# A change to a kernel

A Trainium2 kernel in raw Bass. Each change is traced through the code before it is run; then its result is given, and at the end why.

## The inputs

From the reference program:

~~~python
kernel_name = 'mk_vit_tower_cls_d2_tok_img768_r4_31c7b2'
~~~

The reference program's inputs, by name, type and shape:

~~~text
x: float32 [32, 3, 128, 128]
cls_tok: float32 [1, 1, 192]
L0_tok_a1_n1g: float32 [147]
L0_tok_a1_n1b: float32 [147]
L0_tok_a1_kqvw: float32 [147, 192]
L0_tok_a1_kqvb: float32 [192]
L0_tok_a1_projw: float32 [64, 64]
L0_tok_a1_projb: float32 [64]
L0_tok_a1_n2g: float32 [64]
L0_tok_a1_n2b: float32 [64]
L0_tok_a1_w1: float32 [64, 64]
L0_tok_a1_b1: float32 [64]
L0_tok_a1_w2: float32 [64, 64]
L0_tok_a1_b2: float32 [64]
L0_tok_a1_w: float32 [32, 64]
L0_tok_a2_n1g: float32 [576]
L0_tok_a2_n1b: float32 [576]
L0_tok_a2_kqvw: float32 [576, 192]
L0_tok_a2_kqvb: float32 [192]
L0_tok_a2_projw: float32 [64, 64]
L0_tok_a2_projb: float32 [64]
L0_tok_a2_n2g: float32 [64]
L0_tok_a2_n2b: float32 [64]
L0_tok_a2_w1: float32 [64, 64]
L0_tok_a2_b1: float32 [64]
L0_tok_a2_w2: float32 [64, 64]
L0_tok_a2_b2: float32 [64]
L0_tok_a2_w: float32 [32, 64]
L0_tok_proj_w: float32 [576, 192]
L0_tok_proj_b: float32 [192]
L0_attn_QW_w: float32 [192, 192]
L0_attn_QW_b: float32 [192]
L0_attn_KW_w: float32 [192, 192]
L0_attn_KW_b: float32 [192]
L0_attn_VW_w: float32 [192, 192]
L0_attn_VW_b: float32 [192]
L0_attn_OW_w: float32 [192, 192]
L0_attn_OW_b: float32 [192]
L0_ffn_ln1_g: float32 [192]
L0_ffn_ln1_b: float32 [192]
L0_ffn_qkv_w: float32 [576, 192]
L0_ffn_proj_w: float32 [192, 192]
L0_ffn_proj_b: float32 [192]
L0_ffn_ln2_g: float32 [192]
L0_ffn_ln2_b: float32 [192]
L0_ffn_gate_w: float32 [8, 192]
L0_ffn_gate_b: float32 [8]
L0_ffn_w1: float32 [8, 768, 192]
L0_ffn_b1: float32 [8, 768]
L0_ffn_w2: float32 [8, 192, 768]
L0_ffn_b2: float32 [8, 192]
L1_attn_A_w1: float32 [192, 384]
L1_attn_A_b1: float32 [384]
L1_attn_A_w2: float32 [384, 16]
L1_attn_A_b2: float32 [16]
L1_attn_B_w1: float32 [192, 384]
L1_attn_B_b1: float32 [384]
L1_attn_B_w2: float32 [384, 16]
L1_attn_B_b2: float32 [16]
L1_attn_C_w1: float32 [192, 384]
L1_attn_C_b1: float32 [384]
L1_attn_C_w2: float32 [384, 16]
L1_attn_C_b2: float32 [16]
L1_attn_d_w1: float32 [192, 192]
L1_attn_d_b1: float32 [192]
L1_attn_d_w2: float32 [192, 192]
L1_attn_d_b2: float32 [192]
L1_attn_D_param: float32 [192]
L1_attn_log_dt: float32 [192]
L1_ffn_Wg: float32 [8, 192]
L1_ffn_bg: float32 [8]
L1_ffn_W1: float32 [8, 469, 192]
L1_ffn_W2: float32 [8, 469, 192]
L1_ffn_W3: float32 [8, 192, 469]
~~~

## The kernel

This version passes the check below. Parts that the changes do not touch are left out, as marked.

~~~python
from contextlib import ExitStack
import concourse.bass as bass
from concourse import mybir
from concourse.alu_op_type import AluOpType as ALU
ACT = mybir.ActivationFunctionType
F32 = mybir.dt.float32
I32, U32 = mybir.dt.int32, mybir.dt.uint32
AX_X = mybir.AxisListType.X
PARTS = 128
BANK = 512
IMAGES, CHANNELS, SIDE = 32, 3, 128
EMB, FEATS = 64, 32
# ... lines 13 to 15 left out
def spread(ap, axis, n):
    shape = list(ap.shape)
    return ap.unsqueeze(axis).broadcast_to(shape[:axis] + [n] + shape[axis:])
def wait(eng, sem, n):
    if not isinstance(n, int) or n > 0:
        eng.wait_ge(sem, n)
# ... lines 22 to 24 left out
    def sbuf(self, name, shape, dtype=F32):
        return self.ctx.enter_context(self.nc.sbuf_tensor(f"{self.name}_{name}", shape, dtype))
# ... lines 27 to 33 left out
    nc.gpsimd.affine_select(out=ident[:], in_=ident[:], compare_op=ALU.not_equal, fill=1.0, base=0,
                            pattern=[[-1, PARTS]], channel_multiplier=1).then_inc(done, 1)
# ... lines 36 to 64 left out
def performer(nc, name, src, dst, w, first, image=None):
    quads = 2 if first else 1
    tiles = 4 * quads
    steps = IMAGES if first else IMAGES // 2
# ... lines 69 to 72 left out
    rem = dim - 126
    taps = 9
    early = 1 if first else 2
    COLS = 256
    with ExitStack() as ctx:
        st = Stage(nc, ctx, name)
        ps = st.psum()
        ident = st.sbuf("ident", [PARTS, PARTS])
        W = st.sbuf("W", [PARTS, len(ktiles), COLS])
        Wrem = st.sbuf("Wrem", [PARTS, 4, COLS]) if first else None
        projw1 = st.sbuf("projw1", [EMB + 1, EMB + 1])
        w1 = st.sbuf("w1", [PARTS, PARTS])
        w2 = st.sbuf("w2", [PARTS, PARTS])
        b1 = st.sbuf("b1", [PARTS, 1])
        b2 = st.sbuf("b2", [PARTS, EMB])
        projb = st.sbuf("projb", [PARTS, EMB])
        mask = st.sbuf("mask", [PARTS, 4])
        mhalf = st.sbuf("mhalf", [PARTS, 8])
        epst = st.sbuf("eps", [PARTS, 8])
        X = [st.sbuf(f"X{p}", [PARTS, 21, 35] if first else [PARTS, 4, dim]) for p in range(2)]
# ... lines 93 to 99 left out
                sp.sem_inc(s["load"], 1)
                wait(sp, s["tail"], 2 * (i - 1))
            sp.sem_inc(s["load"], 1)
# ... lines 103 to 255 left out
        hT = st.sbuf("hT", [PARTS, quads if first else nkt, BANK])
        RQ = st.sbuf("RQ", [PARTS, BANK])
        sq = st.sbuf("sq", [PARTS, tiles, 2, EMB])
        xd = st.sbuf("xd", [PARTS, tiles, 2])
        v1 = st.sbuf("v1", [PARTS, tiles, EMB + 1])
        z = st.sbuf("z", [PARTS, 2, tiles, FEATS])
        kpq = st.sbuf("kpq", [PARTS, 2, tiles, FEATS])
        kvT = st.sbuf("kvT", [EMB + 1, 4, FEATS])
        BD = st.sbuf("BD", [PARTS, 4, EMB + 1])
        den = st.sbuf("den", [PARTS, tiles])
        rden = st.sbuf("rden", [PARTS, tiles])
        vp = st.sbuf("vp", [PARTS, tiles, EMB])
        y = st.sbuf("y", [PARTS, tiles, EMB])
        yb = st.sbuf("yb", [PARTS, tiles, EMB])
        stats2 = st.sbuf("stats2", [PARTS, tiles, 6])
        mv2 = st.sbuf("mv2", [PARTS, tiles, 2])
        rstd2 = st.sbuf("rstd2", [PARTS, tiles])
        yn = st.sbuf("yn", [PARTS, tiles, EMB])
        yT = st.sbuf("yT", [PARTS, tiles // 2, PARTS])
        G = st.sbuf("G", [PARTS, tiles // 2, PARTS])
        O = [st.sbuf(f"O{p}", [PARTS, tiles, EMB]) for p in range(2)]
        BDz = st.sbuf("BDz", [IMAGES, 33 * EMB])
        half = tiles // 2 * PARTS
# ... lines 279 to 282 left out
        def bank(b, n=BANK):
            return ps[:, b * BANK:b * BANK + n]
        TB = (0, 1) if first else (4, 5, 0, 4, 5)
        KQ = [ps[:, (2 + 2 * q) * BANK:(4 + 2 * q) * BANK].rearrange("p (t c) -> p t c", c=COLS) for q in range(quads)]
        KV, KP = ps[0:EMB + 1, 6 * BANK:6 * BANK + own * FEATS], ps[:, 6 * BANK + 64:6 * BANK + 64 + EMB + 1]
        NUM = [ps[:, 6 * BANK + 192:6 * BANK + 192 + 4 * (EMB + 1)].rearrange("p (t c) -> p t c", c=EMB + 1),
               ps[:, 7 * BANK:7 * BANK + 4 * (EMB + 1)].rearrange("p (t c) -> p t c", c=EMB + 1)]
# ... lines 290 to 293 left out
        def live(i):
            return 0 <= i < steps if isinstance(i, int) else True
        def schedule(eng, body):
            for t in range(6):
                body(t, t % 2)
            with eng.Fori(6, steps, 2) as t:
                body(t, 0)
                body(t + 1, 1)
            for t in range(steps, steps + 4):
                body(t, t % 2)
# ... lines 304 to 314 left out
            def store(i, p):
                sp.wait_ge(s["fin"], i + 1)
                sp.sem_inc(s["load"], 1)
                if first:
                    for ob in range(4):
                        sp.dma_start(dram(dst, i * pic + (33 + 1 + 8 * ob) * EMB, [(33 * EMB, 32), (1, 8 * EMB)]),
                                     O[p][32 * ob:32 * ob + 32, :, :]).then_inc(s["out%d" % p], 16)
                else:
                    for im in range(2):
                        for tl in range(2):
                            sp.dma_start(dram(dst, (2 * i + im) * pic + (17 * (1 + 8 * tl) + 1) * EMB,
                                              [(17 * EMB, 8), (EMB, 16), (1, EMB)]), O[p][:, 2 * im + tl, :]).then_inc(s["out%d" % p], 16)
# ... lines 327 to 346 left out
            def inverse_root(i, aggr, eps, done, mvt, out):
                pool.wait_ge(s[aggr], tiles * (i + 1))
                nc.gpsimd.tensor_tensor(out[:], mvt[:, :, 1], epst[:, 0:tiles], ALU.add).then_inc(s[eps], 1)
                pool.wait_ge(s[eps], i + 1)
                nc.gpsimd.tensor_tensor(out[:], out[:], mhalf[:, 0:tiles], ALU.pow).then_inc(s[done], 1)
# ... lines 352 to 361 left out
                    nc.gpsimd.tensor_tensor(yb[:], y[:], spread(b2[:], 1, tiles), ALU.add).then_inc(s["yb"], 1)
# ... lines 363 to 368 left out
                        nc.gpsimd.tensor_tensor(out, tail, spread(spread(mv[:, :, 0], 2, 3), 3, 7), ALU.subtract).then_inc(s["tail"], 1)
                        pool.wait_ge(s["tail"], 2 * t + 1)
                        nc.gpsimd.tensor_tensor(hR[:, :, 0:rem], hR[:, :, 0:rem], spread(rstd[:], 2, rem), ALU.mult).then_inc(s["tail"], 1)
# ... lines 372 to 385 left out
            def aggregate(i):
                for j in range(tiles):
                    nc.vector.bn_aggr(mv[:, j, :], stats[:, j, :, :].rearrange("p a b -> p (a b)")).then_inc(s["aggr"], 1)
# ... lines 389 to 395 left out
            def exponent(i, q):
                tl = slice(4 * q, 4 * q + 4)
                dve.wait_ge(s["sq"], quads * i + q + 1)
                nc.vector.reduce_sum(xd[:, tl, :], sq[:, tl, :, :], axis=AX_X).then_inc(s["xd"], 1)
                dve.wait_ge(s["xd"], quads * i + q + 1)
                wait(dve, s["exp"], i)
                dve.wait_ge(s["v"], quads * i + q + 1)
                nc.vector.tensor_tensor(z[:, :, tl, :].rearrange("p a t f -> p t a f"), KQ[q][:, :, 3 * EMB:COLS].rearrange("p t (a f) -> p t a f", a=2),
                                        spread(xd[:, tl, :], 3, FEATS), ALU.subtract).then_inc(s["z"], 1)
# ... lines 405 to 411 left out
                    nc.vector.tensor_scalar(den[:, 4 * q:4 * q + 4], NUM[q][:, :, EMB], 1e-8 * FEATS, None, ALU.add).then_inc(s["den"], 1)
# ... lines 413 to 425 left out
            def aggregate2(i):
                for j in range(tiles):
                    nc.vector.bn_aggr(mv2[:, j, :], stats2[:, j, :]).then_inc(s["aggr2"], 1)
            def normalise2(i):
                dve.wait_ge(s["rstd2"], i + 1)
                wait(dve, s["yt"], i)
                for j in range(tiles):
                    last = nc.vector.tensor_scalar(yn[:, j, :], y[:, j, :], mv2[:, j, 0:1], rstd2[:, j:j + 1], ALU.subtract, ALU.mult)
                last.then_inc(s["norm2"], 1)
            def finish(i, p):
                dve.wait_ge(s["m2"], i + 1)
                dve.wait_ge(s["yb"], i + 1)
                wait(dve, s["out%d" % p], twice(16 * out_dmas, i - 2, p))
                nc.vector.tensor_tensor(O[p][:].rearrange("p t e -> p (t e)"), bank(1, half), yb[:].rearrange("p t e -> p (t e)"),
                                        ALU.add).then_inc(s["fin"], 1)
# ... lines 441 to 448 left out
                    dve.wait_ge(s["stat2"], tiles * (l + 1))
                    dve.sem_inc(s["gate"], 1)
# ... lines 451 to 454 left out
                    dve.wait_ge(s["stat"], tiles * (t + 1))
                    dve.sem_inc(s["gate"], 1)
# ... lines 457 to 467 left out
        def _(act):
            def body(t, p):
# ... lines 470 to 482 left out
                def squares(q):
                    tl = slice(4 * q, 4 * q + 4)
                    act.wait_ge(s["kq"], quads * m + q + 1)
                    wait(act, s["xd"], quads * m)
                    nc.scalar.activation(sq[:, tl, :, :].rearrange("p t a e -> p t (a e)"), KQ[q][:, :, 0:2 * EMB], ACT.Square,
                                         scale=0.5 ** 0.5).then_inc(s["sq"], 1)
                    wait(act, s["kv"], m)
                    wait(act, s["vp"], m)
                    if isinstance(m, int) and m == 0:
                        act.wait_ge(s["ones"], 1)
                    nc.scalar.copy(v1[:, tl, 0:EMB], KQ[q][:, :, 2 * EMB:3 * EMB]).then_inc(s["v"], 1)
                if live(m) and quads == 2:
                    squares(0)
                if live(k):
                    act.wait_ge(s["kv"], k + 1)
                    kv = KV.rearrange("p (i f) -> p i f", f=FEATS)
# ... lines 499 to 512 left out
        def _(pe):
# ... lines 514 to 541 left out
            cuts = [[(0, 0), (0, 1), (0, 2), (0, 3)], [(1, 0), (1, 1)], [(1, 2)], [(1, 3)]] if quads == 2 else \
# ... lines 543 to 562 left out
            def body(t, p):
# ... lines 564 to 587 left out
                    nc.tensor.matmul(KP, kvT[:].rearrange("p r f -> p (r f)"), projw1[:], start=True, stop=True).then_inc(s["kp"], 1)
# ... lines 589 to 604 left out
                    nc.tensor.matmul(bank(0, half), w1[:], yT[:].rearrange("p t c -> p (t c)"), start=True, stop=True).then_inc(s["m1"], 1)
# ... lines 606 to 614 left out
                if live(l):
                    pe.wait_ge(s["gelu"], l + 1)
                    wait(pe, s["fin"], l)
                    for j in range(tiles // 2):
                        last = nc.tensor.matmul(bank(1)[:, PARTS * j:PARTS * j + PARTS], G[:, j, :], w2[:], start=True, stop=True)
                    last.then_inc(s["m2"], 1)
            schedule(pe, body)
def patches(nc, name, image, rows_c, dst, w):
    quads, tiles, steps = 2, 8, IMAGES
    KERN, MAIN, REM, SLOT = 147, 126, 21, 32
    COLS = 256
# ... lines 626 to 629 left out
    half = tiles // 2 * PARTS
    with ExitStack() as ctx:
        st = Stage(nc, ctx, name)
        ps = st.psum()
        ident = st.sbuf("ident", [PARTS, PARTS])
        W = st.sbuf("W", [PARTS, COLS])
        Wrem = st.sbuf("Wrem", [PARTS, COLS])
        projw1 = st.sbuf("projw1", [EMB + 1, EMB + 1])
        w1 = st.sbuf("w1", [PARTS, PARTS])
        w2 = st.sbuf("w2", [PARTS, PARTS])
        b1 = st.sbuf("b1", [PARTS, 1])
        b2 = st.sbuf("b2", [PARTS, EMB])
# ... lines 642 to 650 stand in the diff
        SPANS = ((2, 33), (0, 35), (0, 35), (0, 34))
        def copy(eng, i, p):
            eng.dma_start(dram(rows_c, i * IMG + 2 * LINE, [(SIDE, CHANNELS), (LINE, SIDE), (1, SIDE)]),
                          dram(image, i * (CHANNELS * SIDE * SIDE), [(SIDE * SIDE, CHANNELS), (SIDE, SIDE), (1, SIDE)])).then_inc(s["copied%d" % p], 16)
        def load(eng, i, p):
            wait(eng, s["norm"], i - 1)
            eng.sem_inc(s["load"], 1)
            eng.wait_ge(s["copied%d" % p], twice(16, i, p))
            eng.sem_inc(s["load"], 1)
            for ob, (x0, n) in enumerate(SPANS):
                eng.dma_start(X[p][32 * ob:32 * ob + 32, :, x0:x0 + n],
                              dram(rows_c, i * IMG + 32 * ob - 2 + x0, [(4 * LINE, 32), (SIDE, 21), (1, n)])).then_inc(s["x_in%d" % p], 16)
        with ExitStack() as ctx2:
            s2 = Stage(nc, ctx2, name + "_prep")
            s_w, s_v, s_id, s_ready, s_small, s_clear, s_mask, s_raw, s_gain, s_mean, s_wide, s_kq, s_kqs, s_feat, s_wb, s_b1, s_row, s_gb, s_pad = (
                s2.sem(n) for n in ("w", "v", "id", "ready", "small", "clear", "mask", "raw", "gain", "mean", "wide", "kq", "kqs", "feat", "wb", "b1", "row", "gb", "pad"))
            gb = s2.sbuf("gb", [2, KERN])
            gbp = s2.sbuf("gbp", [2, MAIN + PARTS])
# ... lines 669 to 791 left out
            def _(pe):
# ... lines 793 to 799 left out
                rem, main = ps[:, 0:3 * EMB], ps[0:MAIN, BANK:BANK + 3 * EMB]
# ... lines 801 to 812 left out
                nc.tensor.transpose(ps[:, 4 * BANK:4 * BANK + PARTS], Wrem[:, 0:2 * EMB], ident[:]).then_inc(s_kq, 1)
                pe.wait_ge(s_wb, 1)
                for n, rows in enumerate((MAIN, PARTS)):
                    pe.wait_ge(s_kqs, n + 1)
                    nc.tensor.matmul(ps[0:rows, (5 + n) * BANK:(5 + n) * BANK + 2 * FEATS], WT[:, n, 0:rows], WB[:], start=True, stop=True).then_inc(s_feat, 1)
                pe.wait_ge(s_small, 1)
                nc.tensor.matmul(ps[:, 7 * BANK:7 * BANK + 1], w1[:], n2b[:, 0:1], start=True, stop=True).then_inc(s_b1, 1)
                pe.wait_ge(s_row, 1)
                nc.tensor.matmul(ps[0:EMB + 1, 7 * BANK + PARTS:7 * BANK + PARTS + EMB], pbcol[:], projw1[0:EMB, 0:EMB], start=True, stop=True).then_inc(s_b1, 1)
                pe.wait_ge(s_mask, 3)
                pe.wait_ge(s_row, 3)
                nc.tensor.matmul(ps[:, 7 * BANK + 2 * PARTS:7 * BANK + 3 * PARTS], C64[:], w1[:], start=True, stop=True).then_inc(s_b1, 1)
        H = st.sbuf("H", [PARTS, tiles, MAIN])
        R = st.sbuf("R", [PARTS, tiles, SLOT])
        stats = st.sbuf("stats", [PARTS, tiles, 6])
        mv = st.sbuf("mv", [PARTS, tiles, 2])
        rstd = st.sbuf("rstd", [PARTS, tiles])
        hT = st.sbuf("hT", [PARTS, quads, BANK])
        RQ = st.sbuf("RQ", [PARTS, BANK])
        sq = st.sbuf("sq", [PARTS, tiles, 2, EMB])
        xd = st.sbuf("xd", [PARTS, tiles, 2])
        v1 = [st.sbuf(f"v1{p}", [PARTS, tiles, EMB + 1]) for p in range(2)]
# ... lines 835 to 841 stand in the diff
        yb = st.sbuf("yb", [PARTS, tiles, EMB])
        stats2 = st.sbuf("stats2", [PARTS, tiles, 6])
        mv2 = st.sbuf("mv2", [PARTS, tiles, 2])
        rstd2 = st.sbuf("rstd2", [PARTS, tiles])
        yn = st.sbuf("yn", [PARTS, tiles, EMB])
        yT = st.sbuf("yT", [PARTS, tiles // 2, PARTS])
        G = st.sbuf("G", [PARTS, tiles // 2, PARTS])
        O = [st.sbuf(f"O{p}", [PARTS, tiles, EMB]) for p in range(2)]
        BDz = st.sbuf("BDz", [IMAGES, 33 * EMB])
        def bank(b, n=BANK):
            return ps[:, b * BANK:b * BANK + n]
        KQ = [ps[:, (2 + 2 * q) * BANK:(4 + 2 * q) * BANK].rearrange("p (t c) -> p t c", c=COLS) for q in range(quads)]
# ... lines 854 to 875 stand in the diff
            pic = 33 * 33 * EMB
            def border():
                sp.wait_ge(s["zero"], 1)
                sp.dma_start(dram(dst, 0, [(pic, IMAGES), (1, 33 * EMB)]), BDz[:]).then_inc(s["border"], 16)
                sp.dma_start(dram(dst, 33 * EMB, [(pic, IMAGES), (33 * EMB, 32), (1, EMB)]),
                             BDz[:, 0:32 * EMB].rearrange("p (a b) -> p a b", b=EMB)).then_inc(s["border"], 16)
            def store(i, p):
                sp.wait_ge(s["fin"], i + 1)
                sp.sem_inc(s["load"], 1)
                for ob in range(4):
                    sp.dma_start(dram(dst, i * pic + (33 + 1 + 8 * ob) * EMB, [(33 * EMB, 32), (1, 8 * EMB)]),
                                 O[p][32 * ob:32 * ob + 32, :, :]).then_inc(s["out%d" % p], 16)
            def body(t, p):
                if live(t + 1) and not (isinstance(t, int) and t < EARLY - 1):
                    copy(sp, t + 1, 1 - p)
                if live(t) and not (isinstance(t, int) and t < EARLY):
# ... lines 892 to 900 stand in the diff
        @block.gpsimd
        def _(pool):
            nc.gpsimd.memset(R[:], 0.0).then_inc(s["ones"], 1)
            for p in range(2):
                nc.gpsimd.memset(v1[p][:, :, EMB:EMB + 1], 1.0).then_inc(s["ones"], 1)
# ... lines 906 to 911 stand in the diff
                pool.wait_ge(s[eps], i + 1)
# ... lines 913 to 957 stand in the diff
                    nc.vector.tensor_scalar(den[:, b, :], NUM[b][:, :, EMB], 1e-8 * FEATS, None, ALU.add).then_inc(s["den"], 1)
                dve.wait_ge(s["den"], 2 * (i + 1))
# ... lines 960 to 973 stand in the diff
                dve.wait_ge(s["rstd2"], i + 1)
                wait(dve, s["yt"], i)
                nc.vector.tensor_tensor(yn[:], y[:], spread(rstd2[:], 2, EMB), ALU.mult).then_inc(s["norm2"], 1)
            def finish(i, p):
                dve.wait_ge(s["m2"], i + 1)
                dve.wait_ge(s["yb"], i + 1)
                wait(dve, s["out%d" % p], twice(16 * OUT_DMAS, i - 2, p))
# ... lines 981 to 1160 stand in the diff
def project(nc, src, dst, w, b, cls):
    steps, dim, taps = IMAGES // 2, 576, 9
    ktiles = [(128 * k, 128) for k in range(4)] + [(512, 65)]
    with ExitStack() as ctx:
        st = Stage(nc, ctx, "proj")
        ps = st.psum()
        ident = st.sbuf("ident", [PARTS, PARTS])
        W = st.sbuf("W", [PARTS, 5, DIM])
        DEPTH = 4
        X = [st.sbuf(f"X{p}", [PARTS, dim + 1]) for p in range(DEPTH)]
        XT = st.sbuf("XT", [PARTS, 5, PARTS])
        O = [st.sbuf(f"O{p}", [PARTS, DIM]) for p in range(2)]
        s_w, s_id, s_ones, s_cls = st.sem("w"), st.sem("id"), st.sem("ones"), st.sem("cls")
# ... lines 1174 to 1178 left out
        def _(sp):
            sp.dma_start(dram(dst, 0, [(SEQ * DIM, IMAGES), (1, DIM)]), dram(cls, 0, [(0, IMAGES), (1, DIM)])).then_inc(s_cls, 16)
            for odd in range(2):
                p0, count = EMB * odd, taps // 2 + 1 - odd
                sp.dma_start(W[p0:p0 + EMB, 0:count, :], dram(w, odd * DIM, [(taps * DIM, EMB), (2 * DIM, count), (1, DIM)])).then_inc(s_w, 16)
            sp.dma_start(W[EMB:EMB + 1, 4, :], dram(b, 0, [(DIM, 1), (1, DIM)])).then_inc(s_w, 16)
            def load(i):
# ... lines 1186 to 1252 left out
HEADS = 12
def attention(nc, name, src, raw, rows, known, stats, w, second):
    HG = 6
    with ExitStack() as ctx:
        st = Stage(nc, ctx, name)
        ident = st.sbuf("ident", [PARTS, PARTS])
        WT = st.sbuf("WT", [HALF + 1, 2, 4, DIM])
        mask = st.sbuf("mask", [HALF, HG])
# ... lines 1261 to 1266 left out
        with ExitStack() as ctx2:
# ... lines 1268 to 1277 left out
            COLS, NCH, WB = 416, 5, 4
# ... lines 1279 to 1301 left out
            def _(pool):
# ... lines 1303 to 1305 left out
                nc.gpsimd.affine_select(out=mask[:], in_=mask[:], compare_op=ALU.is_ge, fill=0.0, base=0,
                                        pattern=[[-16, HG]], channel_multiplier=1).then_inc(s_mask, 1)
                pool.wait_ge(s_mask, 2)
                nc.gpsimd.affine_select(out=mask[:], in_=mask[:], compare_op=ALU.is_ge, fill=0.0, base=15,
                                        pattern=[[16, HG]], channel_multiplier=-1).then_inc(s_mask, 1)
# ... lines 1311 to 1385 left out
        with ExitStack() as ctx2:
            s2 = Stage(nc, ctx2, name + "_images")
            ps = s2.psum()
            PAIRS, MAIN, SLOTS = IMAGES // 2, SEQ - 1, HEADS
# ... lines 1390 to 1560 left out
STATE = 16
# ... lines 1562 to 1565 left out
    def __init__(self, nc, st, ps, src, rows, xT, ident, xn, affine=None, raw=None, known=None):
        self.nc, self.ps, self.src, self.rows, self.xT, self.ident, self.xn = nc, ps, src, rows, xT, ident, xn
# ... lines 1568 to 1574 left out
        self.loaded, self.gains, self.ident_done, self.consts, self.stat, self.moment, self.root, self.normed, self.in_psum, self.turned = (
            st.sem("norm_" + n) for n in ("loaded", "gains", "ident", "consts", "stat", "moment", "root", "normed", "in_psum", "turned"))
# ... lines 1577 to 1626 left out
    def copy(self, act):
        if self.affine:
            act.wait_ge(self.gains, 64)
        for n in range(self.COPIES):
            g, kb = n // 2, n % 2
            act.wait_ge(self.in_psum, n + 1)
            out = self.xT[0:HALF, kb, self.PER * TILE * g:self.PER * TILE * (g + 1)]
            got = self.ps[0:HALF, (1 + n % self.BANKS) * BANK:(1 + n % self.BANKS) * BANK + self.PER * TILE]
            if self.affine:
                self.nc.scalar.activation(out, got, ACT.Identity, scale=self.gb[:, 0, kb:kb + 1], bias=self.gb[:, 1, kb:kb + 1]).then_inc(self.turned, 1)
            else:
                self.nc.scalar.copy(out, got).then_inc(self.turned, 1)
def state_space(nc, name, rows, known, stats, gains, bandc, w):
# ... lines 1640 to 1643 left out
    COLS = IMAGES * SPAN
    HCOLS = COLS // 2
    NCH = DIM // 8
# ... lines 1647 to 1653 left out
    with ExitStack() as ctx:
        st = Stage(nc, ctx, name)
        ident = st.sbuf("ident", [PARTS, PARTS])
# ... lines 1657 to 1661 left out
        yT = st.sbuf("yT", [HALF, 2, TOKENS])
# ... lines 1663 to 1841 left out
        with ExitStack() as ctx2:
# ... lines 1843 to 1845 left out
            X = [s2.sbuf(f"X{p}", [PARTS, HCOLS]) for p in range(2)]
# ... lines 1847 to 1964 left out
    cut = hidden if gated else 384
# ... lines 1966 to 1969 left out
        st = Stage(nc, ctx, name)
# ... lines 1971 to 1974 left out
        ident = st.sbuf("ident", [PARTS, PARTS])
# ... lines 1976 to 2279 left out
            def live(i):
                return 0 <= i < ntiles if isinstance(i, int) else True
            def schedule(eng, body):
                for t in range(RING):
                    body(t, t)
                with eng.Fori(RING, ntiles - RING + 1, RING) as t:
                    for n in range(RING):
                        body(t + n, n)
                for t in range(ntiles, ntiles + 2):
                    body(t, t % RING)
# ... lines 2290 to 2437 left out
                def finish(k, n):
                    p = n % 2
                    if not gated:
                        e = expert(dve, k)
                    dve.wait_ge(s_l2, k + 1)
                    if not isinstance(k, int) or k >= 2:
                        dve.wait_ge(s_out[p], 16 * (k // 2) if isinstance(k, int) else (k - p) * 8)
                    if gated:
                        nc.vector.tensor_tensor(Y[p][:], made(p), X[n][:, DIM:2 * DIM], ALU.add).then_inc(s_y, 1)
                    else:
                        nc.vector.tensor_tensor(Y[p][:], made(p), B2[:, bass.ds(e, 1), :].rearrange("p a c -> p (a c)"), ALU.add).then_inc(s_y, 1)
# ... lines 2449 to 2514 left out
    first = {"w": {c: (a["L0_attn_" + c.upper() + "W_w"], 0) for c in "qkvo"}, "b": {c: a["L0_attn_" + c.upper() + "W_b"] for c in "qkvo"}}
# ... lines 2516 to 2550 left out
~~~

## The check

Each version is built for the chip and then run in the instruction-level simulator with its race detector on. The run must end, and the outputs must be finite and agree with the reference within bounds. A version can fail by a data race, a semaphore race, a deadlock, NaN or inf, wrong values, a read of memory that it has not written, or a refusal by the build. The simulator fills memory that was never written with NaN and refuses most reads of bytes that still belong to an earlier tile.

## Change 1, to the kernel above

~~~diff
--- before.py
+++ after.py
@@ -642,9 +642,10 @@
         mhalf = st.sbuf("mhalf", [PARTS, 8])
         epst = st.sbuf("eps", [PARTS, 8])
         X = [st.sbuf(f"X{p}", [PARTS, 21, 35]) for p in range(2)]
-        names = ("x_in0", "x_in1", "out0", "out1", "border", "stat", "aggr", "eps1", "rstd1", "norm", "trans", "tback", "rem", "kq", "sq", "v", "xd", "z", "exp",
-                 "kv", "kvs", "qt", "rq", "kp", "kps", "num", "den", "rden", "ymul", "y", "yb", "stat2", "aggr2",
-                 "eps2", "rstd2", "norm2", "yt", "yts", "m1", "gelu", "m2", "fin", "ones", "zero", "tail", "load", "gate", "edge", "tails", "copied0", "copied1")
+        names = ("x_in0", "x_in1", "out0", "out1", "copied0", "copied1", "border", "edge", "zero", "ones", "load", "gate",
+                 "stat", "aggr", "eps1", "rstd1", "tail", "norm", "tr", "tm0", "tm1", "rem", "th0", "th1", "tails", "kq0", "kq1",
+                 "sq0", "sq1", "v0", "v1", "xd0", "xd1", "z0", "z1", "exp", "kv", "kvs", "qt", "rq", "kp", "kps", "num", "den", "rden", "ymul", "y", "yb",
+                 "stat2", "aggr2", "eps2", "rstd2", "norm2", "yt", "yts", "m1", "gelu", "m2", "fin")
         s = {n: st.sem(n) for n in names}
         def twice(each, i, p):
             return each * (i - p + 2) // 2 if isinstance(i, int) else (i - p) * (each // 2) + each
@@ -835,7 +836,8 @@
         z = st.sbuf("z", [PARTS, 2, tiles, FEATS])
         kpq = st.sbuf("kpq", [PARTS, 2, tiles, FEATS])
         kvT = st.sbuf("kvT", [EMB + 1, 4, FEATS])
-        KPs = st.sbuf("KPs", [PARTS, EMB + 1])
+        BD = st.sbuf("BD", [PARTS, 4, EMB + 1])
+        mask = st.sbuf("mask", [PARTS, 4])
         den = st.sbuf("den", [PARTS, 2, 4])
         rden = st.sbuf("rden", [PARTS, 2, 4])
         y = st.sbuf("y", [PARTS, tiles, EMB])
@@ -854,22 +856,23 @@
         KV, KP = ps[0:EMB + 1, 6 * BANK:6 * BANK + FEATS], ps[:, 6 * BANK + 64:6 * BANK + 64 + EMB + 1]
         NUM = [ps[:, 6 * BANK + 192:6 * BANK + 192 + 4 * (EMB + 1)].rearrange("p (t c) -> p t c", c=EMB + 1),
                ps[:, 7 * BANK:7 * BANK + 4 * (EMB + 1)].rearrange("p (t c) -> p t c", c=EMB + 1)]
-        def every_other(t, b):
-            return t.rearrange("p (c b) e -> p b c e", b=2)[:, b]
         def window(p, j):
             return X[p][:, :, 4 * j:4 * j + 7]
         def windows(p, r0, n):
             return bass.AP(X[p][:].tensor, 35 * r0, [list(X[p][:].ap[0]), [4, tiles], [35, n], [1, 7]])
         def live(i):
             return 0 <= i < steps if isinstance(i, int) else True
-        def schedule(eng, body, end=steps):
-            for t in range(6):
+        def schedule(eng, body, lag, end=steps):
+            first = lag + 2 + lag % 2
+            for t in range(first):
                 body(t, t % 2)
-            with eng.Fori(6, end, 2) as t:
+            with eng.Fori(first, end, 2) as t:
                 body(t, 0)
                 body(t + 1, 1)
-            for t in range(end, steps + 4):
+            for t in range(end, steps + lag):
                 body(t, t % 2)
+        def upto(n):
+            return min(n, steps) if isinstance(n, int) else n
         block = ctx.enter_context(nc.Block())
         @block.sync
         def _(sp):
@@ -892,9 +895,9 @@
                     load(sp, t, p)
                 if isinstance(t, int) and t == 1:
                     border()
-                if live(t - 4):
-                    store(t - 4, p)
-            schedule(sp, body, steps - 2)
+                if live(t - 7):
+                    store(t - 7, 1 - p)
+            schedule(sp, body, 7, steps - 2)
             sp.wait_ge(s["border"], 32)
             for p in range(2):
                 sp.wait_ge(s["out%d" % p], 16 * OUT_DMAS * steps // 2)
@@ -906,6 +909,13 @@
             pool.wait_ge(s["ones"], 3)
             nc.gpsimd.memset(R[:, :, 0:1], 1.0).then_inc(s["ones"], 1)
             nc.gpsimd.memset(BDz[:], 0.0).then_inc(s["zero"], 1)
+            nc.gpsimd.memset(mask[:], 1.0).then_inc(s["ones"], 1)
+            pool.wait_ge(s["ones"], 5)
+            nc.gpsimd.affine_select(out=mask[:], in_=mask[:], compare_op=ALU.is_ge, fill=0.0, base=0,
+                                    pattern=[[-SLOT, 4]], channel_multiplier=1).then_inc(s["ones"], 1)
+            pool.wait_ge(s["ones"], 6)
+            nc.gpsimd.affine_select(out=mask[:], in_=mask[:], compare_op=ALU.is_ge, fill=0.0, base=SLOT - 1,
+                                    pattern=[[SLOT, 4]], channel_multiplier=-1).then_inc(s["ones"], 1)
             def inverse_root(i, aggr, eps, done, mvt, out):
                 pool.wait_ge(s[aggr], tiles * (i + 1))
                 nc.gpsimd.tensor_tensor(out[:], mvt[:, :, 1], epst[:], ALU.add).then_inc(s[eps], 1)
@@ -913,45 +923,51 @@
                 nc.gpsimd.tensor_tensor(out[:], out[:], mhalf[:], ALU.pow).then_inc(s[done], 1)
             def body(t, p):
                 l = t - 3
-                if live(l):
-                    inverse_root(l, "aggr2", "eps2", "rstd2", mv2, rstd2)
                 if live(t):
                     wait(pool, s["norm"], t)
                     inverse_root(t, "aggr", "eps1", "rstd1", mv, rstd)
                     pool.wait_ge(s["rstd1"], t + 1)
-                    wait(pool, s["trans"], 3 * t)
+                    wait(pool, s["tr"], t)
                     nc.gpsimd.tensor_tensor(R[:, :, 1:1 + REM].rearrange("p t (a b) -> p t a b", b=7), windows(p, 18, 3),
                                             spread(spread(rstd[:], 2, 3), 3, 7), ALU.mult).then_inc(s["tail"], 1)
+                    wait(pool, s["tm0"], t)
+                    wait(pool, s["tm1"], t)
                     nc.gpsimd.tensor_tensor(H[:].rearrange("p t (a b) -> p t a b", b=7), windows(p, 0, 18),
                                             spread(spread(rstd[:], 2, 18), 3, 7), ALU.mult).then_inc(s["norm"], 1)
                 if live(l):
+                    wait(pool, s["norm2"], l)
+                    inverse_root(l, "aggr2", "eps2", "rstd2", mv2, rstd2)
                     pool.wait_ge(s["y"], l + 1)
                     wait(pool, s["fin"], l)
                     nc.gpsimd.tensor_tensor(yb[:], y[:], spread(b2[:], 1, tiles), ALU.add).then_inc(s["yb"], 1)
-            schedule(pool, body)
+            schedule(pool, body, 3)
         @block.vector
         def _(dve):
+            dve.wait_ge(s["ones"], 7)
             def statistics(i, p):
-                wait(dve, s["eps1"], i)
+                wait(dve, s["aggr"], tiles * i)
                 dve.wait_ge(s["x_in%d" % p], twice(16 * IN_DMAS, i, p))
                 for j in range(tiles):
                     nc.vector.bn_stats(stats[:, j, :], window(p, j)).then_inc(s["stat"], 1)
             def aggregate(i):
+                dve.wait_ge(s["stat"], tiles * (i + 1))
+                wait(dve, s["eps1"], i)
+                dve.sem_inc(s["gate"], 1)
                 for j in range(tiles):
                     nc.vector.bn_aggr(mv[:, j, :], stats[:, j, :]).then_inc(s["aggr"], 1)
             def exponent(i, q):
                 tl = slice(4 * q, 4 * q + 4)
-                dve.wait_ge(s["sq"], quads * i + q + 1)
-                nc.vector.reduce_sum(xd[:, tl, :], sq[:, tl, :, :], axis=AX_X).then_inc(s["xd"], 1)
-                dve.wait_ge(s["xd"], quads * i + q + 1)
+                dve.wait_ge(s["sq%d" % q], i + 1)
+                nc.vector.reduce_sum(xd[:, tl, :], sq[:, tl, :, :], axis=AX_X).then_inc(s["xd%d" % q], 1)
+                dve.wait_ge(s["xd%d" % q], i + 1)
                 wait(dve, s["exp"], i)
-                dve.wait_ge(s["v"], quads * i + q + 1)
+                dve.wait_ge(s["v%d" % q], i + 1)
                 nc.vector.tensor_tensor(z[:, :, tl, :].rearrange("p a t f -> p t a f"), KQ[q][:, :, 3 * EMB:COLS].rearrange("p t (a f) -> p t a f", a=2),
-                                        spread(xd[:, tl, :], 3, FEATS), ALU.subtract).then_inc(s["z"], 1)
+                                        spread(xd[:, tl, :], 3, FEATS), ALU.subtract).then_inc(s["z%d" % q], 1)
             def keep_kp(i):
                 dve.wait_ge(s["kp"], i + 1)
                 wait(dve, s["num"], 2 * i)
-                nc.vector.tensor_copy(KPs[:], KP).then_inc(s["kps"], 1)
+                nc.vector.tensor_tensor(BD[:], spread(KP, 1, 4), spread(mask[:], 2, EMB + 1), ALU.mult).then_inc(s["kps"], 1)
             def attend(i, p):
                 dve.wait_ge(s["num"], 2 * (i + 1))
                 for b in range(2):
@@ -960,14 +976,18 @@
                 nc.vector.reciprocal(rden[:], den[:]).then_inc(s["rden"], 1)
                 dve.wait_ge(s["rden"], i + 1)
                 wait(dve, s["yb"], i)
+                wait(dve, s["norm2"], i)
                 for b in range(2):
-                    nc.vector.tensor_tensor(every_other(y[:], b), NUM[b][:, :, 0:EMB], spread(rden[:, b, :], 2, EMB), ALU.mult).then_inc(s["ymul"], 1)
+                    nc.vector.tensor_tensor(y[:, 4 * b:4 * b + 4, :], NUM[b][:, :, 0:EMB], spread(rden[:, b, :], 2, EMB), ALU.mult).then_inc(s["ymul"], 1)
                 dve.wait_ge(s["ymul"], 2 * (i + 1))
                 nc.vector.tensor_tensor(y[:], y[:], v1[p][:, :, 0:EMB], ALU.add).then_inc(s["y"], 1)
                 dve.wait_ge(s["y"], i + 1)
                 for j in range(tiles):
                     nc.vector.bn_stats(stats2[:, j, :], y[:, j, :]).then_inc(s["stat2"], 1)
             def aggregate2(i):
+                dve.wait_ge(s["stat2"], tiles * (i + 1))
+                wait(dve, s["eps2"], i)
+                dve.sem_inc(s["gate"], 1)
                 for j in range(tiles):
                     nc.vector.bn_aggr(mv2[:, j, :], stats2[:, j, :]).then_inc(s["aggr2"], 1)
             def normalise2(i):
@@ -981,180 +1001,186 @@
                 nc.vector.tensor_tensor(O[p][:].rearrange("p t e -> p (t e)"), bank(1, half), yb[:].rearrange("p t e -> p (t e)"),
                                         ALU.add).then_inc(s["fin"], 1)
             def body(t, p):
-                l = t - 3
-                if live(t - 2):
-                    exponent(t - 2, quads - 1)
+                if live(t - 6):
+                    finish(t - 6, p)
                 if live(t - 4):
-                    finish(t - 4, p)
-                if live(l):
-                    attend(l, 1 - p)
-                    dve.wait_ge(s["stat2"], tiles * (l + 1))
-                    dve.sem_inc(s["gate"], 1)
-                    aggregate2(l)
+                    keep_kp(t - 4)
+                if live(t - 1):
+                    aggregate(t - 1)
+                if live(t - 3):
+                    exponent(t - 3, 1)
+                if live(t - 4):
+                    attend(t - 4, p)
+                    aggregate2(t - 4)
                 if live(t):
                     statistics(t, p)
-                    dve.wait_ge(s["stat"], tiles * (t + 1))
-                    dve.sem_inc(s["gate"], 1)
-                    aggregate(t)
-                if live(l):
-                    normalise2(l)
-                if live(t - 1):
-                    exponent(t - 1, 0)
+                if live(t - 4):
+                    normalise2(t - 4)
                 if live(t - 2):
-                    keep_kp(t - 2)
-            schedule(dve, body)
+                    exponent(t - 2, 0)
+            schedule(dve, body, 6)
         @block.scalar
         def _(act):
+            def squares(i, q):
+                tl = slice(4 * q, 4 * q + 4)
+                act.wait_ge(s["kq%d" % q], i + 1)
+                wait(act, s["xd%d" % q], i)
+                nc.scalar.activation(sq[:, tl, :, :].rearrange("p t a e -> p t (a e)"), KQ[q][:, :, 0:2 * EMB], ACT.Square,
+                                     scale=0.5 ** 0.5).then_inc(s["sq%d" % q], 1)
+            def values(i, q, p):
+                tl = slice(4 * q, 4 * q + 4)
+                act.wait_ge(s["kq%d" % q], i + 1)
+                wait(act, s["y"], i - 1)
+                if isinstance(i, int) and i == 0:
+                    act.wait_ge(s["ones"], 3)
+                nc.scalar.copy(v1[p][:, tl, 0:EMB], KQ[q][:, :, 2 * EMB:3 * EMB]).then_inc(s["v%d" % q], 1)
             def body(t, p):
-                m, k, l = t - 1, t - 2, t - 3
+                m, k, l, n = t - 1, t - 2, t - 3, t - 4
+                if live(n):
+                    act.wait_ge(s["m1"], n + 1)
+                    wait(act, s["m2"], n)
+                    nc.scalar.activation(G[:].rearrange("p t c -> p (t c)"), bank(0, half), ACT.Gelu, bias=b1[:, 0:1]).then_inc(s["gelu"], 1)
                 if live(m):
-                    act.wait_ge(s["trans"], 3 * m + 1)
-                    nc.scalar.copy(RQ[:, 0:256], bank(3)[:, 0:256]).then_inc(s["rem"], 1)
-                    for q in range(quads):
-                        act.wait_ge(s["trans"], 3 * m + 2 + q)
-                        nc.scalar.copy(hT[0:MAIN, q, :], ps[0:MAIN, q * BANK:(q + 1) * BANK]).then_inc(s["tback"], 1)
-                if live(k):
-                    act.wait_ge(s["z"], quads * (k + 1))
-                    wait(act, s["qt"], k)
-                    nc.scalar.activation(kpq[:].rearrange("p a t f -> p (a t f)"), z[:].rearrange("p a t f -> p (a t f)"), ACT.Exp).then_inc(s["exp"], 1)
-                def squares(q):
-                    tl = slice(4 * q, 4 * q + 4)
-                    act.wait_ge(s["kq"], quads * m + q + 1)
-                    wait(act, s["xd"], quads * m)
-                    nc.scalar.activation(sq[:, tl, :, :].rearrange("p t a e -> p t (a e)"), KQ[q][:, :, 0:2 * EMB], ACT.Square,
-                                         scale=0.5 ** 0.5).then_inc(s["sq"], 1)
-                    wait(act, s["y"], m - 1)
-                    if isinstance(m, int) and m == 0:
-                        act.wait_ge(s["ones"], 3)
-                    nc.scalar.copy(v1[1 - p][:, tl, 0:EMB], KQ[q][:, :, 2 * EMB:3 * EMB]).then_inc(s["v"], 1)
-                if live(m):
-                    squares(0)
+                    values(m, 0, 1 - p)
+                    squares(m, 0)
                 if live(k):
                     act.wait_ge(s["kv"], k + 1)
+                    wait(act, s["kp"], k)
                     nc.scalar.copy(kvT[:], spread(KV, 1, 4)).then_inc(s["kvs"], 1)
-                if live(k):
                     act.wait_ge(s["qt"], k + 1)
+                    wait(act, s["num"], 2 * k)
                     nc.scalar.copy(RQ[:, 256:256 + PARTS * quads], bank(7)[:, 256:256 + PARTS * quads]).then_inc(s["rq"], 1)
+                if live(m):
+                    squares(m, 1)
+                    values(m, 1, 1 - p)
                 if live(l):
                     act.wait_ge(s["yt"], l + 1)
+                    wait(act, s["m1"], l)
                     nc.scalar.copy(yT[:].rearrange("p t c -> p (t c)"), bank(7, half)).then_inc(s["yts"], 1)
-                if live(l):
-                    act.wait_ge(s["m1"], l + 1)
-                    nc.scalar.activation(G[:].rearrange("p t c -> p (t c)"), bank(0, half), ACT.Gelu, bias=b1[:, 0:1]).then_inc(s["gelu"], 1)
+                if live(t):
+                    for q in range(quads):
+                        act.wait_ge(s["tm%d" % q], t + 1)
+                        wait(act, s["kq%d" % q], t)
+                        nc.scalar.copy(hT[0:MAIN, q, :], ps[0:MAIN, q * BANK:(q + 1) * BANK]).then_inc(s["th%d" % q], 1)
+                    act.wait_ge(s["tr"], t + 1)
+                    nc.scalar.copy(RQ[:, 0:256], bank(3)[:, 0:256]).then_inc(s["rem"], 1)
                 if live(m):
-                    squares(1)
-            schedule(act, body)
+                    act.wait_ge(s["z0"], m + 1)
+                    act.wait_ge(s["z1"], m + 1)
+                    wait(act, s["kv"], m)
+                    wait(act, s["qt"], m)
+                    nc.scalar.activation(kpq[:].rearrange("p a t f -> p (a t f)"), z[:].rearrange("p a t f -> p (a t f)"), ACT.Exp).then_inc(s["exp"], 1)
+            schedule(act, body, 4)
         @block.tensor
         def _(pe):
-            def turn_tail(m):
-                pe.wait_ge(s["tail"], m + 1)
-                if isinstance(m, int) and m == 0:
+            def turn_tail(i):
+                pe.wait_ge(s["tail"], i + 1)
+                if isinstance(i, int) and i == 0:
                     pe.wait_ge(s["ones"], 4)
-                if not isinstance(m, int) or m >= 1:
-                    pe.wait_ge(s["z"], 2 * m - 1)
-                    pe.wait_ge(s["v"], 2 * m - 1)
+                wait(pe, s["z0"], i)
                 for h in range(quads):
                     last = nc.tensor.transpose(bank(3)[:, PARTS * h:PARTS * h + PARTS],
                                                R[:, 4 * h:4 * h + 4, :].rearrange("p t c -> p (t c)"), ident[:])
-                last.then_inc(s["trans"], 1)
-            def turn_main(m, q):
+                last.then_inc(s["tr"], 1)
+            def turn_main(i, q):
+                pe.wait_ge(s["norm"], i + 1)
                 if q == 0:
-                    pe.wait_ge(s["norm"], m + 1)
-                    wait(pe, s["gelu"], m - 2)
-                    wait(pe, s["tback"], quads * m)
+                    wait(pe, s["gelu"], i - 3)
                 else:
-                    wait(pe, s["fin"], m - 2)
+                    wait(pe, s["fin"], i - 3)
                 for j in range(4):
                     last = nc.tensor.transpose(ps[0:MAIN, q * BANK + PARTS * j:q * BANK + PARTS * j + PARTS], H[:, 4 * q + j, :], ident[:])
-                last.then_inc(s["trans"], 1)
-            sets = [((0, 0), (0, 2), (1, 1), (1, 3)), ((0, 1), (0, 3), (1, 0), (1, 2))]
-            def matmul_tails(m, odd):
-                if odd == 0:
-                    pe.wait_ge(s["rem"], m + 1)
-                    wait(pe, s["z"], quads * m)
-                    wait(pe, s["v"], quads * m)
-                else:
-                    pe.wait_ge(s["tails"], m + 1)
-                for q, r in sets[odd]:
+                last.then_inc(s["tm%d" % q], 1)
+            def add_tails(i, tiles_):
+                for q, r in tiles_:
                     last = nc.tensor.matmul(KQ[q][:, r, :], RQ[SLOT * r:SLOT * r + SLOT, PARTS * q:PARTS * q + PARTS],
-                                     Wrem[SLOT * r:SLOT * r + SLOT, :], start=True, stop=False)
-                if odd == 0:
-                    last.then_inc(s["tails"], 1)
-            cuts = [sets[0], sets[1][0:2], sets[1][2:3], sets[1][3:4]]
-            def matmuls(m, cut):
-                for q, j in cuts[cut]:
-                    if cut == 0:
-                        pe.wait_ge(s["tback"], quads * m + q + 1)
+                                            Wrem[SLOT * r:SLOT * r + SLOT, :], start=True, stop=False)
+                return last
+            def add_mains(i, tiles_):
+                for q, j in tiles_:
                     last = nc.tensor.matmul(KQ[q][:, j, :], hT[0:MAIN, q, PARTS * j:PARTS * j + PARTS], W[0:MAIN, :], start=False, stop=True)
-                    if cut in (1, 3) and (q, j) == cuts[cut][-1]:
-                        last.then_inc(s["kq"], 1)
-            def numerators(k, first):
-                if first:
-                    pe.wait_ge(s["kps"], k + 1)
-                    pe.wait_ge(s["rq"], k + 1)
-                else:
-                    pe.wait_ge(s["num"], 2 * k + 1)
-                for j in (0, 1, 4, 5) if first else (2, 3, 6, 7):
-                    q, r = divmod(j, 4)
-                    last = nc.tensor.matmul(NUM[j % 2][:, j // 2, :], RQ[SLOT * r:SLOT * r + SLOT, 256 + PARTS * q:256 + PARTS * q + PARTS],
-                                            KPs[SLOT * r:SLOT * r + SLOT, :], start=True, stop=True)
-                last.then_inc(s["num"], 1)
+                return last
+            def first_half(i):
+                pe.wait_ge(s["rem"], i + 1)
+                wait(pe, s["z0"], i)
+                wait(pe, s["z1"], i)
+                add_tails(i, ((0, 0), (0, 2), (1, 1), (1, 3))).then_inc(s["tails"], 1)
+                pe.wait_ge(s["th0"], i + 1)
+                pe.wait_ge(s["th1"], i + 1)
+                add_mains(i, ((0, 0), (0, 2), (1, 1), (1, 3)))
+            def second_half(i):
+                pe.wait_ge(s["tails"], i + 1)
+                add_tails(i, ((0, 1), (0, 3), (1, 0), (1, 2)))
+                add_mains(i, ((0, 1), (0, 3))).then_inc(s["kq0"], 1)
+            def last_mains(i):
+                add_mains(i, ((1, 2), (1, 0))).then_inc(s["kq1"], 1)
+            def keys_values(i, p):
+                pe.wait_ge(s["exp"], i + 1)
+                wait(pe, s["ymul"], 2 * i - 1)
+                for j in range(tiles):
+                    last = nc.tensor.matmul(KV, v1[p][:, j, :], kpq[:, 0, j, :], start=(j == 0), stop=(j == tiles - 1))
+                last.then_inc(s["kv"], 1)
+            def turn_queries(i):
+                pe.wait_ge(s["exp"], i + 1)
+                wait(pe, s["ymul"], 2 * i)
+                for q in range(quads):
+                    last = nc.tensor.transpose(bank(7)[:, 256 + PARTS * q:256 + PARTS * q + PARTS],
+                                               kpq[:, 1, 4 * q:4 * q + 4, :].rearrange("p t f -> p (t f)"), ident[:])
+                last.then_inc(s["qt"], 1)
+            def project_keys(i):
+                pe.wait_ge(s["kvs"], i + 1)
+                nc.tensor.matmul(KP, kvT[:].rearrange("p r f -> p (r f)"), projw1[:], start=True, stop=True).then_inc(s["kp"], 1)
+            def numerators(i):
+                pe.wait_ge(s["kps"], i + 1)
+                pe.wait_ge(s["rq"], i + 1)
+                wait(pe, s["yts"], i)
+                for q in range(quads):
+                    nc.tensor.matmul(NUM[q].rearrange("p t c -> p (t c)"), RQ[:, 256 + PARTS * q:256 + PARTS * q + PARTS], BD[:].rearrange("p r c -> p (r c)"),
+                                     start=True, stop=True).then_inc(s["num"], 1)
+            def turn_y(i):
+                pe.wait_ge(s["norm2"], i + 1)
+                pe.wait_ge(s["rq"], upto(i + 2))
+                for j in range(tiles // 2):
+                    last = nc.tensor.transpose(bank(7)[:, PARTS * j:PARTS * j + PARTS],
+                                               yn[:, 2 * j:2 * j + 2, :].rearrange("p t e -> p (t e)"), ident[:])
+                last.then_inc(s["yt"], 1)
+            def mlp1(i):
+                pe.wait_ge(s["yts"], i + 1)
+                pe.wait_ge(s["th0"], upto(i + 4))
+                nc.tensor.matmul(bank(0, half), w1[:], yT[:].rearrange("p t c -> p (t c)"), start=True, stop=True).then_inc(s["m1"], 1)
+            def mlp2(i):
+                pe.wait_ge(s["gelu"], i + 1)
+                pe.wait_ge(s["th1"], upto(i + 4))
+                for j in range(tiles // 2):
+                    last = nc.tensor.matmul(bank(1)[:, PARTS * j:PARTS * j + PARTS], G[:, j, :], w2[:], start=True, stop=True)
+                last.then_inc(s["m2"], 1)
             def body(t, p):
-                m, k, l = t - 1, t - 2, t - 3
-                if live(m):
-                    turn_tail(m)
-                    turn_main(m, 0)
-                    turn_main(m, 1)
-                    matmul_tails(m, 0)
-                    matmuls(m, 0)
-                if live(k):
-                    pe.wait_ge(s["exp"], k + 1)
-                    wait(pe, s["ymul"], quads * (k - 1) + 1 if not isinstance(k, int) or k >= 1 else 0)
-                    for j in range(tiles):
-                        last = nc.tensor.matmul(KV, v1[p][:, j, :], kpq[:, 0, j, :], start=(j == 0), stop=(j == tiles - 1))
-                    last.then_inc(s["kv"], 1)
-                if live(k):
-                    wait(pe, s["ymul"], quads * (l + 1))
-                    for q in range(quads):
-                        last = nc.tensor.transpose(bank(7)[:, 256 + PARTS * q:256 + PARTS * q + PARTS],
-                                                   kpq[:, 1, 4 * q:4 * q + 4, :].rearrange("p t f -> p (t f)"), ident[:])
-                    last.then_inc(s["qt"], 1)
-                if live(m):
-                    matmul_tails(m, 1)
-                    matmuls(m, 1)
-                if live(k):
-                    pe.wait_ge(s["kvs"], k + 1)
-                    nc.tensor.matmul(KP, kvT[:].rearrange("p r f -> p (r f)"), projw1[:], start=True, stop=True).then_inc(s["kp"], 1)
-                if live(l):
-                    pe.wait_ge(s["norm2"], l + 1)
-                    if live(k):
-                        pe.wait_ge(s["rq"], k + 1)
-                    else:
-                        wait(pe, s["ymul"], quads * (l + 1))
-                    for j in range(tiles // 2):
-                        last = nc.tensor.transpose(bank(7)[:, PARTS * j:PARTS * j + PARTS],
-                                                   yn[:, 2 * j:2 * j + 2, :].rearrange("p t e -> p (t e)"), ident[:])
-                    last.then_inc(s["yt"], 1)
-                if live(m):
-                    matmuls(m, 2)
-                if live(l):
-                    pe.wait_ge(s["yts"], l + 1)
-                    if live(m):
-                        pe.wait_ge(s["tback"], quads * (m + 1))
-                    nc.tensor.matmul(bank(0, half), w1[:], yT[:].rearrange("p t c -> p (t c)"), start=True, stop=True).then_inc(s["m1"], 1)
-                if live(k):
-                    numerators(k, True)
-                if live(m):
-                    matmuls(m, 3)
-                if live(k):
-                    numerators(k, False)
-                if live(l):
-                    pe.wait_ge(s["gelu"], l + 1)
-                    wait(pe, s["fin"], l)
-                    for j in range(tiles // 2):
-                        last = nc.tensor.matmul(bank(1)[:, PARTS * j:PARTS * j + PARTS], G[:, j, :], w2[:], start=True, stop=True)
-                    last.then_inc(s["m2"], 1)
-            schedule(pe, body)
+                if live(t - 5):
+                    mlp2(t - 5)
+                if live(t - 4):
+                    turn_y(t - 4)
+                if live(t - 3):
+                    project_keys(t - 3)
+                if live(t - 1):
+                    turn_tail(t - 1)
+                    turn_main(t - 1, 1)
+                if live(t - 3):
+                    numerators(t - 3)
+                if live(t - 4):
+                    mlp1(t - 4)
+                if live(t - 1):
+                    first_half(t - 1)
+                if live(t - 2):
+                    keys_values(t - 2, p)
+                if live(t - 1):
+                    second_half(t - 1)
+                if live(t):
+                    turn_main(t, 0)
+                if live(t - 2):
+                    turn_queries(t - 2)
+                if live(t - 1):
+                    last_mains(t - 1)
+            schedule(pe, body, 5)
 DIM, SEQ, HALF = 192, 65, 96
 TOKENS = IMAGES * SEQ
 TILE, NTILE = 104, 20
~~~

### Trace

1. Hunks, all in `patches`.
- Semaphores: `trans`, `tback`, `kq`, `sq`, `v`, `xd`, `z` split per quad; `tr` is new.
- `KPs` gives way to `BD` and `mask`.
- `schedule` takes a `lag`; `upto` clamps to `steps`.
- sp: `store(t - 7, 1 - p)`.
- pool: builds `mask` on `ones`; new waits `tr`, `tm0`, `tm1`, `norm2`.
- dve: `BD` from `KP` (bank 6) and `mask`; `y` in blocks of four; new order.
- act and pe: new order; `numerators` is two full matmuls; banks 0 to 7.

2. Loops. `first` is 10 for sp, 6 for pool and act, 8 for dve and pe; ends 30 and 32 give even spans. Parities: `O` for image i is written with p = i%2 (t = i+6) and stored with 1 - p at t = i+7, again i%2. `v1` is i%2 in `values`, `keys_values` and `attend`. `mask`: `ones` counts 1 to 4, the memset makes 5, the selects 6 and 7, each behind a wait, and dve waits for 7. Partitions 32r to 32r+31 keep 1 in column r, so tile 4q+r lands in `NUM[q][:, r]`, matching `y[:, 4 * b:4 * b + 4, :]`. Each output is 260 fp32: columns 192 to 452 of bank 6, 0 to 260 of bank 7.

3. Can every wait be met? Trips: dve t runs finish(t-6), keep_kp(t-4), aggregate(t-1), exponent(t-3,1), attend/aggregate2(t-4), statistics(t), normalise2(t-4), exponent(t-2,0). pe t runs mlp2(t-5), turn_y(t-4), project_keys(t-3), turn_tail(t-1), turn_main(t-1,1), numerators(t-3), mlp1(t-4), first_half(t-1), keys_values(t-2), second_half(t-1), turn_main(t,0), turn_queries(t-2), last_mains(t-1).
Image 0: statistics in dve 0, aggregate in dve 1, pool 0 gives `tail` = `norm` = 1, pe 0 does turn_main(0,0), pe 1 the rest; act 0 copies `hT` and `RQ`, so first_half(0) proceeds. keys_values(0) in pe 2 needs `exp` ≥ 1 from the end of act 1, which needs `z1` ≥ 1 from exponent(0,1) in dve 3, which needs `sq1`, `v1` from act 1 after `kq1` (end of pe 1). All met.
In steady state dve t+1 runs beside pe t and act t-1:
- keep_kp(t-3) needs project_keys(t-3), early in pe t; that needs `kvs` from act t-1, which needs `kv` from pe t-1.
- turn_tail(t-1) needs pool t-1's `tail`, from aggregate(t-1) in dve t, and `z0` ≥ t-1 from the end of dve t, which needs `kq0` of image t-2 from pe t-1.
- turn_main(t-1,1) needs `fin` ≥ t-4: finish(t-5) opens dve t+1 and needs mlp2(t-5), which opens pe t and needs `gelu` from the start of act t-1 and `th1` ≥ t-1 from act t-2.
- mlp1(t-4) needs `yts` from act t-1, after turn_y(t-4), and `th0` ≥ t from act t-1, after turn_main(t-1,0) in pe t-1.
- first_half(t-1) needs `z1` ≥ t-1: exponent(t-3,1), dve t.
- keys_values(t-2) needs `exp` ≥ t-1, from the end of act t-1, needing exponent(t-2,1) in dve t+1, which precedes attend. Its `ymul` ≥ 2t-5 is attend(t-3) in dve t+1, needing numerators(t-3), already issued.
- turn_main(t,0) needs pool t's `norm`: aggregate(t) in dve t+1, `tm1` ≥ t from pe t. Pool t-1's tail needs `norm2` ≥ t-4, `y` ≥ t-3 (dve t) and `fin` ≥ t-4 (dve t+1 start).
- turn_y(t-4) needs normalise2(t-4) in dve t, needing `rstd2` from pool t-1, after its `norm` of image t-1, which needs `tm1` ≥ t-1 from pe t-1. statistics(t) needs load(t): `norm` ≥ t-1, and store(t-8) before it needs `fin` ≥ t-7.
No cycle appears. At the end `upto` holds `th0`, `th1`, `rq` at 32; inside `Fori` the largest are 31 (mlp1(27)) and 29.

4. Bank 6: does dve read while pe writes? keep_kp(i) reads `KP` after `kp`; numerators(i) waits `kps`. KV(i+1) waits `ymul` ≥ 2i+1, past the read of `NUM[0]`(i). act's `KV` read for image k ends before project_keys(k) through `kvs`; it starts after `kv`, hence after attend(k-1)'s bank 6 reads. numerators(i) overwrites `NUM[0]` after `kps`(i), which follows `kp`(i), `kvs`(i), `kv`(i) and `ymul` ≥ 2i-1. Closed by that chain.

5. Bank 7. Sequence: turn_queries(i) waits `ymul` ≥ 2i; act copies after `qt`; turn_y(i-1) waits `rq` ≥ i+1; act's `yT` copy follows `yt`; numerators(i) waits `yts` ≥ i; attend(i) reads after `num`. The previous `yT` copy, image i-2, against turn_queries(i): numerators(i-1) waited `yts` ≥ i-1 and `ymul` follows it. For turn_y(31), `rq` ≥ 32 does not cover attend(31), but `norm2` ≥ 32 does, since `ymul` was awaited on dve before normalise2.

6. Banks 0 and 1. Bank 0: turn_main(t,0) waits `gelu` ≥ t-3, the Gelu of image t-4 that reads mlp1(t-4); mlp1(i) waits `th0` ≥ i+4, the copy of image i+3. In the tail mlp1(29) overwrites after Gelu(28)? It waits `yts` ≥ 30; on act that copy comes after `act.wait_ge(s["m1"], ...)` and the issue of Gelu(28), and pe's mlp2 of image 28 (start of pe 33) waits `gelu` ≥ 29 before mlp1(29). Ordered. Bank 1: mlp2(i) waits `th1`; turn_main(i,1) waits `fin` ≥ i-3. The removed block held `wait(pe, s["fin"], l)`. Is mlp2(i) still behind finish(i-1)? In pe t-1, turn_main(t-2,1) waits `fin` ≥ t-5 = i, valid while t-2 ≤ 31, so i ≤ 28. For mlp2(29), pe 34: `gelu` ≥ 30 is act 33, after `m1`(29), `yts`(29), `yt`(29), `norm2` ≥ 30. normalise2(29) is in dve 33; finish(28) is in dve 34. But normalise2(29) follows attend(29), which waits `yb` ≥ 29 only: yb(28), which waited `fin` ≥ 28. turn_y(30) waits `norm2` ≥ 31 but comes after mlp2(29). Before it, pe 33 waits: `exp` ≥ 32 comes from exponent(31,1) in dve 34, issued after finish(28), for keys_values(31) at t = 33.

7. That link needs completion, not issue. keys_values(31) waits `ymul` ≥ 61, attend(30) in dve 34, which waits `yb` ≥ 30: yb(29) in pool waited `fin` ≥ 29. So mlp2(29) is ordered behind finish(28). mlp2(30), pe 35, needs `fin` ≥ 30, finish(29), which opens dve 35. pe 34 waits `norm2` ≥ 31 (dve 34), `kvs`, `kps` ≥ 32: keep_kp(31), dve 35, issued directly after finish(29) with waits on `kp` and `num` only. No semaphore carries `fin` ≥ 30, yet `kps` fires from a later instruction of the same queue; the Trainium skill, "PSUM — Partial Sum Buffer", calls that queue strict FIFO, and the increment fires at keep_kp's completion, after finish(29)'s reads were consumed. mlp2(31) follows turn_y(31), whose `norm2` ≥ 32 is dve 35, while finish(30) opens dve 36. Its `gelu` ≥ 32 chain ends at `norm2` ≥ 32 and `yb` ≥ 31, that is `fin` ≥ 30, finish(29). Nothing orders mlp2(31)'s write of bank 1 after finish(30)'s read: `wait(act, s["m2"], n)` orders only against mlp2(30). finish(30) may also stall on `out0`.

8. Remaining. Banks 2 to 5: `z0`, `z1` follow `sq` and `v` through exponent's waits; two groups per bank are separated by `tails` and matmul order. `H`, `R`, `hT`, `kpq`, `BD`, `mv` each carry a wait for the previous reader. `RQ[:, 0:256]` rewrite follows `kq1` ≥ t.

9. Forecast. No deadlock is found, and layout and counts agree. The last trip leaves mlp2(31)'s write of bank 1 unordered against finish(30)'s read, on every schedule as far as semaphores go; mlp2(30) against finish(29) rests on queue order alone. A data race is expected in the drain.

Verdict before the run: it fails with a data race (chance of passing: 14 in 100).

### Result

The version failed with a data race.

~~~text
PsumBankConflict: PSUM bank conflict (core 0): PE WRITE(a1_psum) and the earlier DVE READ(a1_psum) both use PSUM bank 1, partitions 0-31, and nothing orders them: the earlier instruction is DVE instruction #1475 and engine PE is only synchronized with DVE instructions through #1474.
Prior Instruction I-1499 : DVE TensorTensor wait:S[a1_out0]>=960 out=[dt.float32@a1_O0_set:[[512, 128], [1, 512]]] in=[dt.float32@a1_psum_set+512:[[4096, 128], [1, 512]], dt.float32@a1_yb_set:[[512, 128], [1, 512]]] op=AluOpType.add  update:S[a1_fin]++1
Current Instruction I-2565 :  PE Matmult wait:S[a1_th1]>=32 out=[dt.float32@a1_psum_set+512:[[4096, 128], [1, 128]]] in=[dt.float32@a1_w2_set:[[128, 128], [1, 128]], dt.float32@a1_G_set:[[512, 128], [1, 128]]] start_tensor_calc=True stop_tensor_calc=True tile_size=(128, 128) tile_position=(0, 0) 
~~~

## Trying a fix

Step 7 found this pair. `out0` ≥ 960 on the DVE instruction marks `finish(30)`, #1475; the PE matmul with `th1` ≥ 32 is `mlp2(31)`, ordered only through #1474. `mlp2` needs its removed wait, `fin` ≥ i, which also covers `mlp2(30)` directly.

~~~diff
--- before.py
+++ after.py
@@ -1152,4 +1152,5 @@
                 pe.wait_ge(s["gelu"], i + 1)
                 pe.wait_ge(s["th1"], upto(i + 4))
+                wait(pe, s["fin"], i)
                 for j in range(tiles // 2):
                     last = nc.tensor.matmul(bank(1)[:, PARTS * j:PARTS * j + PARTS], G[:, j, :], w2[:], start=True, stop=True)
~~~

`fin` ≥ i puts each bank 1 write after the previous image's read, including both drain cases. The awaited `finish(i - 1)` needs only `mlp2(i - 1)`, `yb` and an older store, so no cycle follows; `finish(i)` waits for `m2` from this matmul, so its increment comes after the wait. All earlier trips ran without a report. The remaining risk is wrong values or a fault in left-out lines or later calls, which is modest. Chance of passing: 90 in 100.

The patched version passed the check.

The run confirms that the wait closes the reported pair; the patched version was not run on a chip. It cures the fault. Inside `Fori`, for i up to 26, `turn_main(i+3, 1)` already waits for `fin` ≥ i, so the wait repeats that order. Nothing needed is given up. The list of what `finish(i - 1)` needs leaves out the DVE queue: it also stands behind dve trip i+4. For the last two images that trip ends in `normalise2(i)`, which `turn_y(i)` has already awaited on pe, so there is still no cycle. Reading `out0` ≥ 960 as `finish(30)` assumes an `OUT_DMAS` of 4, which is not printed but agrees with the four DMAs in `store`.

## Why change 1 failed

Before the change, `wait(pe, s["fin"], l)` stood directly before the `w2` matmuls into `bank(1)`. The rule is in the message and in the Trainium skill, "PSUM — Partial Sum Buffer": two engines on one bank × quadrant must be ordered by semaphore. By that page an overlap on a chip raises `PSUM_COLLISION`, and colliding readers mostly get wrong data; a `finish(30)` stalled on `out0` could also add image 31's product (not run).

The trace in hindsight. Step 7 decided it, following the dropped `fin` wait found in step 6 to `mlp2(31)` against `finish(30)`.

A false line stands in step 3: "first_half(t-1) needs `z1` ≥ t-1: exponent(t-3,1), dve t". That count is reached by exponent(t-2,1), in dve t+1; its inputs come from act t-1, and what stands before it in dve t+1 needs from pe t only mlp2(t-5) and project_keys(t-3), both ahead of first_half(t-1), so no cycle follows.

On the doubt over `mlp2(30)` against `finish(29)`: the message reports the later pair, so the simulator likely accepted the `kps` ≥ 32 link through DVE order; that settles nothing about the chip. The patched version orders this pair directly with `fin` ≥ 30. Step 7's claim that the reads were consumed was inferred from queue order.

To carry over. When a rescheduled pipeline drops a wait on the previous reader of a PSUM bank, or of any other reused buffer, because another stage's wait implies it, run the drain trips by hand: that stage stops at the last image while the writer still has images to go.
